# A change to a kernel

A Trainium2 kernel in Tile for eight cores. Each change is traced through the code before it is run; then its result is given, and at the end why.

## The inputs

From the reference program:

~~~python
kernel_name = 'mk_metaformer_d1_conv_nhwc96_18c720'
~~~

The reference program's inputs, by name, type and shape, before any split over the cores:

~~~text
x: bfloat16 [8, 128, 128, 96]
L0_conv_w1: bfloat16 [192, 96]
L0_conv_soa1_scale: bfloat16 [1]
L0_conv_soa1_bias: bfloat16 [1]
L0_conv_cw0: bfloat16 [16, 9, 192, 2]
L0_conv_cw1: bfloat16 [8, 4, 192, 2]
L0_conv_cw2: bfloat16 [24, 13, 192, 2]
L0_conv_sp_w: bfloat16 [48, 96]
L0_conv_bn_gamma: bfloat16 [48]
L0_conv_bn_beta: bfloat16 [48]
L0_conv_bn_mean: bfloat16 [48]
L0_conv_bn_var: bfloat16 [48]
L0_conv_fc1: bfloat16 [36, 144]
L0_conv_mlp_scale: bfloat16 [1]
L0_conv_mlp_bias: bfloat16 [1]
L0_conv_fc2: bfloat16 [576, 36]
L0_conv_w2: bfloat16 [96, 192]
L0_ffn_W1: bfloat16 [384, 96]
L0_ffn_b1: bfloat16 [384]
L0_ffn_W2: bfloat16 [96, 384]
L0_ffn_b2: bfloat16 [96]
~~~

## The kernel

This version passes the check below.

~~~python
import numpy as np
import ml_dtypes
from concourse import mybir, bass
from concourse.libnrt import PhysicalAddress, get_dma_mask_from_physical, logical_to_physical_core_id
A = mybir.AluOpType
AF = mybir.ActivationFunctionType
BF = mybir.dt.bfloat16
F32 = mybir.dt.float32
F16 = mybir.dt.float16
U16 = mybir.dt.uint16
ET = mybir.EngineType
AX = mybir.AxisListType
MAGIC = float(2 ** 31)
N = 128
SCALES = [(16, 9), (8, 4), (24, 13)]
LK = list(range(1, 64)) + [0, 64]
def input_shard_spec():
    return {"x": (("core_a", "core_b", "hbm"), None, None, None)}
def _cubic(t, a=-0.75):
    t = abs(t)
    if t <= 1.0:
        return (a + 2) * t ** 3 - (a + 3) * t ** 2 + 1.0
    if t < 2.0:
        return a * t ** 3 - 5 * a * t ** 2 + 8 * a * t - 4 * a
    return 0.0
def _rmat(old, new):
    m = np.zeros((new, old), np.float64)
    for j in range(new):
        s = j * (old - 1) / (new - 1) if new > 1 else 0.0
        f = int(np.floor(s))
        for k in range(-1, 3):
            m[j, min(max(f + k, 0), old - 1)] += _cubic(s - (f + k))
    return m
def _tables():
    k = np.arange(N)
    ang = 2 * np.pi * np.outer(k, k) / N
    C, S = np.cos(ang), np.sin(ang)
    lk = np.array(LK)
    FH = np.concatenate([C[:, lk], -S[:, 1:64]], 1) / N
    FWr = np.concatenate([C, -S], 1)
    FWi = np.concatenate([S, C], 1)
    IH = np.zeros((N, N))
    for p in range(65):
        IH[p] = (1 if LK[p] in (0, 64) else 2) * C[LK[p]] / N
    for p in range(65, 128):
        IH[p] = -2 * S[p - 64] / N
    R = np.zeros((N, 2, N))
    E = np.zeros((3, N))
    off = 0
    for s, (_, b) in enumerate(SCALES):
        Rw = _rmat(b, 65)
        for j in range(b):
            for base in (0, 64):
                rp, rn = base + off + j, base + 26 + off + j
                E[s, rp] = E[s, rn] = 1
                for kw in range(N):
                    if kw <= 64:
                        w = 0.5 if kw in (0, 64) else 1.0
                        R[rp, :, kw] = w * Rw[kw, j]
                    v = 0.5 * Rw[kw, j] if kw in (0, 64) else (Rw[N - kw, j] if kw > 64 else 0.0)
                    R[rn, 0, kw], R[rn, 1, kw] = v, -v
        off += b
    tab = np.concatenate([FH, FWr, FWi, C, -S, IH, R.reshape(N, 256), np.eye(N)], 1)
    perm = LK + list(range(127, 64, -1))
    rht = np.zeros((24, 3, N))
    for s, (a, _) in enumerate(SCALES):
        rht[:a, s] = _rmat(a, N)[perm].T
    return (tab.astype(ml_dtypes.bfloat16), rht.reshape(24, 3 * N).astype(ml_dtypes.bfloat16),
            E.reshape(1, 3 * N).astype(ml_dtypes.bfloat16), np.eye(N).astype(np.float16))
def kernel(tc, ins, outs):
    nc = tc.nc
    out = outs[0]
    x = ins["x"][0]
    P = {k[len("L0_"):]: v[:] for k, v in ins.items() if k != "x"}
    V, S, G, T = nc.vector, nc.scalar, nc.gpsimd, nc.tensor
    tab_d, rht_d, sel_d, id16_d = [nc.inline_tensor(a, f"tab{i}") for i, a in enumerate(_tables())]
    def evac(eng, o, i):
        if eng is S:
            S.copy(o, i)
        else:
            V.tensor_copy(o, i)
    with tc.sbuf_pool(name="cst", bufs=1) as cp, tc.sbuf_pool(name="big", bufs=1) as big, \
            tc.tile_pool(name="drm", bufs=1, space=bass.MemoryType.DRAM) as dp:
        xt = big.tile([128, 12288], BF, name="xt", offset=0)
        TR = big.tile([128, 33, 2, 192], BF, name="TR", offset=24576)
        Y = big.tile([128, 129 * 192], BF, name="Y", offset=49920)
        rr = big.tile([128, 240, 128], BF, name="rr", offset=99456)
        tab = cp.tile([128, 1408], BF, name="tab")
        FH0, FWr, FWi = tab[:, 0:128], tab[:, 128:384], tab[:, 384:640]
        IWc, IWs, IH = tab[:, 640:768], tab[:, 768:896], tab[:, 896:1024]
        R = tab[:, 1024:1280].rearrange("p (c k) -> p c k", c=2)
        ID = tab[:, 1280:1408]
        id16 = cp.tile([128, 128], F16, name="id16")
        sel = cp.tile([1, 3, 128], BF, name="sel")
        ones = cp.tile([128, 128], BF, name="ones")
        w1sp = cp.tile([97, 240], BF, name="w1sp")
        w2A = cp.tile([128, 96], BF, name="w2A")
        w2B = cp.tile([128, 192], BF, name="w2B")
        w2C = cp.tile([128, 96], BF, name="w2C")
        W1T = cp.tile([96, 3, 128], F16, name="W1T")
        W2T = cp.tile([128, 3, 96], F16, name="W2T")
        b1 = cp.tile([128, 3], F32, name="b1")
        b2 = cp.tile([128, 96], F16, name="b2")
        f1a = cp.tile([96, 36], BF, name="f1a")
        f1b = cp.tile([48, 36], BF, name="f1b")
        f2 = cp.tile([36, 576], BF, name="f2")
        sc = cp.tile([128, 4], F32, name="sc")
        FHs = cp.tile([128, 128], BF, name="FHs")
        r2 = cp.tile([128, 192], BF, name="r2")
        TT = [cp.tile([128, 2, 2, 384], BF, name=f"TT{i}") for i in range(3)]
        xnT = [cp.tile([97, 2048], BF, name=f"xnT{i}") for i in range(2)]
        gacc = cp.tile([96, 16], F32, name="gacc")
        eps = cp.tile([128, 2], F32, name="eps")
        Td = dp.tile([128, 26, 2, 192], BF, name="Td")
        class Over:
            def __init__(self, at, end):
                self.at, self.end = at, end
            def tile(self, shape, dt, name):
                t = big.tile(shape, dt, name=name, offset=self.at)
                self.at += -(-int(np.prod(shape[1:])) * (4 if dt == F32 else 2) // 64) * 64
                assert self.at <= self.end
                return t
        def w3(ap, c=96):
            return ap.rearrange("p (w c) -> p w c", c=c)
        def ln_stats(pool, src, nw, ei, want_mean):
            st = pool.tile([128, nw, 6], F32, name="st")
            for w in range(nw):
                V.bn_stats(st[:, w, :], src[:, w * 96:(w + 1) * 96])
            sm = pool.tile([128, 4, nw], F32, name="sm")
            me, mo, qe, qo = st[:, :, 1], st[:, :, 4], st[:, :, 2], st[:, :, 5]
            V.tensor_tensor(sm[:, 0], me, mo, A.subtract)
            V.tensor_tensor(sm[:, 1], qe, qo, A.add)
            V.tensor_tensor(sm[:, 0], sm[:, 0], sm[:, 0], A.mult)
            V.scalar_tensor_tensor(sm[:, 1], sm[:, 0], 24.0, sm[:, 1], A.mult, A.add)
            S.activation(sm[:, 2], sm[:, 1], AF.Sqrt, bias=eps[:, ei:ei + 1], scale=1.0 / 96)
            if want_mean:
                V.tensor_tensor(sm[:, 3], me, mo, A.add)
                V.tensor_scalar(sm[:, 3], sm[:, 3], 0.5, None, A.mult)
            V.reciprocal(sm[:, 2], sm[:, 2])
            return sm
        def quant(o, i):
            V.tensor_scalar(o.bitcast(U16), i.bitcast(U16), MAGIC, MAGIC, A.add, A.subtract)
        wp = Over(49920, 99456)
        ms = tc.manual_schedule
        with tc.sbuf_pool(name="s1", bufs=2) as sp, tc.psum_pool(name="p1t", bufs=2) as pt, \
                tc.psum_pool(name="p1", bufs=2) as pz, tc.psum_pool(name="p1s", bufs=1) as pa, ms():
            w1n = wp.tile([96, 2, 97], BF, name="w1n")
            spn = wp.tile([48, 97], BF, name="spn")
            bn = wp.tile([48, 4], BF, name="bn")
            W1n = wp.tile([128, 3, 96], BF, name="W1n")
            W2n = wp.tile([96, 384], BF, name="W2n")
            b1n = wp.tile([128, 3], BF, name="b1n")
            b2n = wp.tile([1, 96], BF, name="b2n")
            f1n = wp.tile([36, 144], BF, name="f1n")
            f2n = wp.tile([96, 6, 36], BF, name="f2n")
            w2n = wp.tile([96, 192], BF, name="w2n")
            scn = wp.tile([1, 4], BF, name="scn")
            rht = wp.tile([24, 3, 128], BF, name="rht")
            cw = [wp.tile([a, b, 192, 2], BF, name=f"cw{s}") for s, (a, b) in enumerate(SCALES)]
            SP = nc.sync
            S.dma_start(out=w1n[:, :, 0:96], in_=P["conv_w1"].rearrange("(j p) c -> p j c", p=96))
            S.dma_start(out=spn[:, 0:96], in_=P["conv_sp_w"][:, :])
            for i, k in enumerate(("gamma", "beta", "mean", "var")):
                S.dma_start(out=bn[:, i:i + 1], in_=P["conv_bn_" + k].unsqueeze(1))
            xf = x.rearrange("h w c -> h (w c)")
            def load(q):
                SP.dma_start(out=xt[:, q * 1536:(q + 1) * 1536], in_=xf[:, q * 1536:(q + 1) * 1536])
            load(0)
            SP.dma_start(out=tab[:], in_=tab_d[:])
            load(1)
            SP.dma_start(out=rht[:], in_=rht_d[:].rearrange("a (s k) -> a s k", s=3))
            for s in range(3):
                SP.dma_start(out=cw[s][:], in_=P[f"conv_cw{s}"])
            for q in range(2, 8):
                load(q)
            SP.dma_start(out=f1n[:], in_=P["conv_fc1"][:, :])
            SP.dma_start(out=f2n[:], in_=P["conv_fc2"].rearrange("(j p) c -> p j c", p=96))
            for i, k in enumerate(("conv_soa1_scale", "conv_soa1_bias", "conv_mlp_scale", "conv_mlp_bias")):
                SP.dma_start(out=scn[:, i:i + 1], in_=P[k].unsqueeze(0))
            SP.dma_start(out=sel[:], in_=sel_d[:].rearrange("o (s k) -> o s k", s=3))
            SP.dma_start(out=w2n[:], in_=P["conv_w2"][:, :])
            SP.dma_start(out=W1n[:], in_=P["ffn_W1"].rearrange("(j p) c -> p j c", p=128))
            SP.dma_start(out=W2n[:], in_=P["ffn_W2"][:, :])
            SP.dma_start(out=b1n[:], in_=P["ffn_b1"].rearrange("(j p) -> p j", p=128))
            SP.dma_start(out=b2n[:], in_=P["ffn_b2"].unsqueeze(0))
            SP.dma_start(out=id16[:], in_=id16_d[:])
            V.memset(eps[:, 0:1], 1e-6)
            V.memset(eps[:, 1:2], 1e-5)
            V.memset(ones[:], 1.0)
            for t in xnT:
                G.memset(t[96:97, :], 1.0)
            sps = pa.tile([1, 384], F32, name="sps")
            def wps(shape=(128, 384), dt=F32):
                return pa.tile(list(shape), dt, name="wps")
            def tr(o, i, idt):
                k, m = i.shape
                ps = wps((128, 128), i.dtype)
                T.transpose(ps[0:m, 0:k], i, idt[0:k, 0:k])
                V.tensor_copy(o, ps[0:m, 0:k])
            mn = wp.tile([96, 4], F32, name="mn")
            bf = wp.tile([48, 4], F32, name="bf")
            ab = wp.tile([48, 3], F32, name="ab")
            Ts = wp.tile([128, 26, 2, 192], BF, name="Ts")
            W1h = wp.tile([128, 3, 96], F16, name="W1h")
            W2h = wp.tile([96, 384], F16, name="W2h")
            bh = wp.tile([128, 4], F16, name="bh")
            b2h = wp.tile([1, 96], F16, name="b2h")
            on16 = wp.tile([1, 128], F16, name="on16")
            w2p = wp.tile([96, 128], BF, name="w2p")
            def prep_w1():
                V.tensor_reduce(mn[:, 0:2], w1n[:, :, 0:96], AX.X, A.add)
                V.memset(w1n[:, :, 96:97], 0.0)
                V.tensor_scalar(mn[:, 0:2], mn[:, 0:2], 1.0 / 96, None, A.mult)
                for j in range(2):
                    V.tensor_scalar(w1n[:, j, 0:96], w1n[:, j, 0:96], mn[:, j:j + 1], None, A.subtract)
                V.tensor_copy(bf[:], bn[:])
                S.activation(ab[:, 0:1], bf[:, 3:4], AF.Sqrt, bias=eps[0:48, 1:2])
                V.tensor_reduce(ab[:, 2:3], spn[:, 0:96], AX.X, A.add)
                V.tensor_scalar(ab[:, 2:3], ab[:, 2:3], 1.0 / 96, None, A.mult)
                V.reciprocal(ab[:, 0:1], ab[:, 0:1])
                V.tensor_tensor(ab[:, 0:1], ab[:, 0:1], bf[:, 0:1], A.mult)
                V.tensor_tensor(ab[:, 1:2], ab[:, 0:1], bf[:, 2:3], A.mult)
                V.tensor_tensor(ab[:, 1:2], bf[:, 1:2], ab[:, 1:2], A.subtract)
                V.tensor_scalar(spn[:, 0:96], spn[:, 0:96], ab[:, 2:3], ab[:, 0:1], A.subtract, A.mult)
                V.tensor_copy(spn[:, 96:97], ab[:, 1:2])
                for j in range(2):
                    tr(w1sp[:, j * 96:(j + 1) * 96], w1n[:, j, :], ID)
                tr(w1sp[:, 192:240], spn[:], ID)
            sj = [(s, j) for s, (a, b) in enumerate(SCALES) for j in range(b)]
            def filt(n0, n, eng):
                ps = pz.tile([128, 2, 512], F32, name="zp")
                for i in range(n):
                    s, j = sj[n0 + i]
                    T.matmul(ps[:, i, 0:384], rht[0:SCALES[s][0], s, :], cw[s][:, j].rearrange("a m c -> a (m c)"),
                             start=True, stop=True)
                evac(eng, Ts[:, n0:n0 + n], ps[:, 0:n, 0:384].rearrange("p j (m c) -> p j c m", c=2))
            def filt_out():
                SP.dma_start(out=Td[:], in_=Ts[:])
                Tsrc = Td[:].rearrange("k b c m -> b k c m")
                def rows(i0, n):
                    return Tsrc[:, i0:i0 + 2 * n - 1:2]
                SP.dma_start(out=TR[0:26, 0:33], in_=rows(0, 33))
                SP.dma_start(out=TR[26:52, 0:32], in_=rows(65, 32))
                SP.dma_start(out=TR[26:52, 32:33], in_=rows(64, 1))
                SP.dma_start(out=TR[64:90, 0:32], in_=rows(1, 32))
                SP.dma_start(out=TR[90:116, 0:31], in_=rows(66, 31))
                SP.dma_start(out=TR[90:116, 31:32], in_=rows(63, 1))
            def prep_small():
                ps = wps()
                T.matmul(ps[:, 0:4], ones[0:1, :], scn[:], start=True, stop=True)
                V.tensor_copy(sc[:], ps[:, 0:4])
                V.tensor_scalar(FHs[:], FH0, sc[:, 0:1], None, A.mult)
                V.tensor_reduce(mn[0:36, 2:3], f1n[:, 0:96], AX.X, A.add)
                V.tensor_scalar(mn[0:36, 2:3], mn[0:36, 2:3], 1.0 / 96, None, A.mult)
                V.tensor_scalar(f1n[:, 0:96], f1n[:, 0:96], mn[0:36, 2:3], None, A.subtract)
                tr(f1a[:], f1n[:, 0:96], ID)
                tr(f1b[:], f1n[:, 96:144], ID)
            def prep_f2(j0):
                for j in range(j0, j0 + 3):
                    tr(f2[:, j * 96:(j + 1) * 96], f2n[:, j, :], ID)
            def prep_w2():
                for i in range(3):
                    G.memset(TT[i][:], 0.0)
                V.memset(w2B[:], 0.0)
                V.tensor_copy(w2p[:, 0:64], w2n[:, 128:192])
                V.tensor_copy(w2p[:, 64:128], w2n[:, 0:64])
                tr(w2A[:], w2n[:, 0:128], ID)
                tr(w2C[:], w2n[:, 64:192], ID)
                ps = wps((128, 128), BF)
                T.transpose(ps[:, 0:96], w2p[:], ID[0:96, 0:96])
                V.tensor_copy(w2B[0:64, 0:96], ps[0:64, 0:96])
                V.tensor_copy(w2B[64:128, 96:192], ps[64:128, 0:96])
            def prep_ffn():
                V.tensor_copy(W1h[:], W1n[:])
                quant(W1h[:], W1h[:])
                V.tensor_copy(W2h[:], W2n[:])
                quant(W2h[:], W2h[:])
                V.tensor_copy(bh[:, 0:3], b1n[:])
                quant(bh[:, 0:3], bh[:, 0:3])
                V.tensor_copy(b1[:], bh[:, 0:3])
                V.tensor_copy(b2h[:], b2n[:])
                quant(b2h[:], b2h[:])
                V.memset(on16[:], 1.0)
                ps = wps()
                T.matmul(ps[:, 0:96], on16[:], b2h[:], start=True, stop=True)
                V.tensor_copy(b2[:], ps[:, 0:96])
            def prep_ffn2():
                for j in range(3):
                    tr(W1T[:, j, :], W1h[:, j, :], id16)
                    tr(W2T[:, j, :], W2h[:, j * 128:(j + 1) * 128], id16)
            xns, sms = {}, {}
            def s_norm(q):
                xs = xt[:, q * 1536:(q + 1) * 1536]
                sm = ln_stats(sp, xs, 16, 0, False)
                xn = xns[q] = sp.tile([128, 1536], BF, name="xn")
                G.tensor_tensor(w3(xn[:]), w3(xs), sm[:, 2].unsqueeze(2).to_broadcast([128, 16, 96]), A.mult)
            def s_tr(q):
                xn, xT = xns.pop(q), xnT[q % 2]
                for hf in range(2):
                    tp = pt.tile([96, 1024], BF, name="tp")
                    for w in range(8):
                        ww = hf * 8 + w
                        T.transpose(tp[:, w * 128:(w + 1) * 128], xn[:, ww * 96:(ww + 1) * 96], ID)
                    S.activation(xT[0:96, hf * 1024:(hf + 1) * 1024], tp[:], AF.Copy,
                                 accum_out=gacc[:, q * 2 + hf:q * 2 + hf + 1])
            def s_z(q):
                xT = xnT[q % 2]
                for w4 in range(4):
                    zp = pz.tile([128, 4, 256], F32, name="zp")
                    for j in range(4):
                        w = w4 * 4 + j
                        T.matmul(zp[:, j, 0:240], xT[:, w * 128:(w + 1) * 128], w1sp[:], start=True, stop=True)
                    w0 = q * 16 + w4 * 4
                    S.activation(rr[:, :, w0:w0 + 4].rearrange("p m w -> p w m"), zp[:, :, 0:240], AF.Relu)
            def s_sq(q):
                for h in range(2):
                    w0 = q * 16 + h * 8
                    T.matmul(sps[:], ones[:, 0:1], rr[:, 192:240, w0:w0 + 8],
                             start=(q == 0 and h == 0), stop=(q == 7 and h == 1))
                for eng, a, b in ((V, 0, 144), (G, 144, 192)):
                    sq = rr[:, a:b, q * 16:(q + 1) * 16]
                    eng.tensor_tensor(sq, sq, sq, A.mult)
            s_norm(0)
            prep_w1()
            s_norm(1)
            for i in range(13):
                filt(2 * i, 2, S if i % 2 else V)
            s_tr(0)
            filt_out()
            bgs = {1: prep_small, 2: lambda: prep_f2(0), 3: lambda: prep_f2(3), 4: prep_w2, 5: prep_ffn, 6: prep_ffn2}
            for k in range(8):
                if k < 6:
                    s_norm(k + 2)
                s_z(k)
                if k < 7:
                    s_tr(k + 1)
                s_sq(k)
                if k in bgs:
                    bgs[k]()
            gs = cp.tile([96, 2], F32, name="gs")
            gb = cp.tile([96, 1], BF, name="gb")
            sf = cp.tile([1, 48], F32, name="sf")
            sb = cp.tile([1, 48], BF, name="sb")
            ss = cp.tile([48, 1], BF, name="ss")
            V.tensor_reduce(gs[:, 0:1], gacc[:], AX.X, A.add)
            V.tensor_scalar(gb[:], gs[:, 0:1], 1.0 / 16384, None, A.mult)
            V.tensor_reduce(sf[:], sps[:].rearrange("o (m w) -> o m w", w=8), AX.X, A.add)
            V.tensor_scalar(sb[:], sf[:], 1.0 / 16384, None, A.mult)
            st_ = wps()
            T.matmul(st_[0:48, 0:1], sb[:], ones[0:1, 0:1], start=True, stop=True)
            V.tensor_copy(ss[:], st_[0:48, 0:1])
            hp = wps()
            T.matmul(hp[0:36, 0:1], f1a[:], gb[:], start=True, stop=False)
            T.matmul(hp[0:36, 0:1], f1b[:], ss[:], start=False, stop=True)
            hm = cp.tile([36, 2], F32, name="hm")
            hb = cp.tile([36, 1], BF, name="hb")
            V.tensor_scalar(hm[:, 0:1], hp[0:36, 0:1], 0.0, None, A.max)
            V.tensor_tensor(hm[:, 1:2], hm[:, 0:1], hm[:, 0:1], A.mult)
            V.tensor_scalar(hb[:], hm[:, 1:2], sc[0:36, 2:3], sc[0:36, 3:4], A.mult, A.add)
        lg = cp.tile([1, 3, 192], F32, name="lg")
        mx = cp.tile([1, 192], F32, name="mx")
        rb = cp.tile([1, 3, 192], BF, name="rb")
        bc = lambda ap: ap.unsqueeze(1).to_broadcast([1, 3, 192])
        Yv = Y[:, 0:128 * 192].rearrange("p (k m) -> p m k", m=192)
        with tc.psum_pool(name="p2", bufs=3, reuse_waits="tile") as pp, \
                tc.psum_pool(name="p2r", bufs=1, reuse_waits="tile") as pr, ms():
            def route0():
                G.memset(Y[:, 128 * 192:129 * 192], 0.0)
                lp = pr.tile([128, 2, 512], F32, name="lp")
                for s in range(3):
                    T.matmul(lp[0:1, s // 2, (s % 2) * 192:(s % 2) * 192 + 192], hb[:], f2[:, s * 192:(s + 1) * 192],
                             start=True, stop=True)
                V.tensor_copy(lg[:, 0:2], lp[0:1, 0, 0:384].rearrange("o (s m) -> o s m", s=2))
                V.tensor_copy(lg[:, 2], lp[0:1, 1, 0:192])
            def route1():
                V.tensor_tensor(mx[:], lg[:, 0], lg[:, 1], A.max)
                V.tensor_tensor(mx[:], mx[:], lg[:, 2], A.max)
                V.tensor_tensor(lg[:], lg[:], bc(mx[:]), A.subtract)
                S.activation(lg[:], lg[:], AF.Exp)
            def route2():
                V.tensor_tensor(mx[:], lg[:, 0], lg[:, 1], A.add)
                V.tensor_tensor(mx[:], mx[:], lg[:, 2], A.add)
                V.reciprocal(mx[:], mx[:])
                V.tensor_tensor(rb[:], lg[:], bc(mx[:]), A.mult)
            def route3():
                rp = pr.tile([128, 2, 512], F32, name="lp")
                for s in range(3):
                    T.matmul(rp[:, 0, 0:192], sel[:, s, :], rb[:, s, :], start=(s == 0), stop=(s == 2))
                V.tensor_copy(r2[:], rp[:, 0, 0:192])
            route = {2: route0, 5: route1, 9: route2, 13: route3}
            for mg in range(24):
                yp = pp.tile([128, 8, 128], F32, name="yp")
                for j in range(8):
                    T.matmul(yp[:, j, :], rr[:, mg * 8 + j, :], FHs[:], start=True, stop=True)
                evac(S if mg % 2 else V, Yv[:, mg * 8:mg * 8 + 8, :], yp[:])
                if mg in route:
                    route[mg]()
            dc = Y[:, 63 * 192:64 * 192]
            V.tensor_scalar(dc, dc, sc[:, 1:2], None, A.add)
        U = big.tile([128, 96, 194], BF, name="U", offset=99456)
        Vt = big.tile([128, 12288], BF, name="Vt", offset=24576)
        with tc.sbuf_pool(name="s3", bufs=2) as sp, tc.psum_pool(name="px", bufs=3) as px, \
                tc.psum_pool(name="pg", bufs=3) as pg, tc.psum_pool(name="pu", bufs=2) as pu:
            ov = Over(136704, 160896)
            XGP = [[ov.tile([128, 6, 2, 128], BF, name=f"{n}{i}") for n in ("Xs", "Gs", "PA")] for i in range(2)]
            st = {}
            def f_tt(gi):
                np_ = 2 if gi < 16 else 1
                tt = TT[gi % 3]
                V.tensor_tensor(tt[0:52, 0:np_, :, 0:192], TR[0:52, 2 * gi:2 * gi + np_],
                                r2[0:52].unsqueeze(1).unsqueeze(1).to_broadcast([52, np_, 2, 192]), A.mult)
                if np_ == 2:
                    G.tensor_tensor(tt[64:116, :, :, 192:384], TR[64:116, 2 * gi:2 * gi + 2],
                                    r2[64:116].unsqueeze(1).unsqueeze(1).to_broadcast([52, 2, 2, 192]), A.mult)
            def f_x(gi):
                nq = 6 if gi < 16 else 2
                tt = TT[gi % 3]
                Xs, Gs, PA = XGP[gi % 2]
                for q2 in range(nq // 2):
                    gp = pg.tile([128, 2, 2, 128], F32, name="gp")
                    xp = px.tile([128, 2, 256], F32, name="xp")
                    for j in range(2):
                        q = q2 * 2 + j
                        p2, ty = q // 3, q % 3
                        for c in range(2):
                            T.matmul(gp[:, j, c, :], tt[:, p2, c, ty * 128:(ty + 1) * 128], R[:, c, :], start=True, stop=True)
                        Q = gi * 6 + q
                        im = Q <= 94
                        T.matmul(xp[:, j, :], Y[:, 128 * Q:128 * Q + 128], FWr, start=True, stop=not im)
                        if im:
                            T.matmul(xp[:, j, :], Y[:, 12480 + 128 * Q:12480 + 128 * Q + 128], FWi, start=False, stop=True)
                    S.copy(Gs[:, q2 * 2:q2 * 2 + 2], gp[:])
                    evac(V if q2 == 1 else S, Xs[:, q2 * 2:q2 * 2 + 2].rearrange("p q c k -> p q (c k)"), xp[:])
            def f_z(gi):
                nq = 6 if gi < 16 else 2
                Xs, Gs, PA = XGP[gi % 2]
                PB = sp.tile([128, 6, 2, 128], BF, name="PB")
                Zr = sp.tile([128, 6, 128], BF, name="Zr")
                Zi = sp.tile([128, 6, 128], BF, name="Zi")
                n = slice(0, nq)
                V.tensor_tensor(PB[:, n, 0], Xs[:, n, 0], Gs[:, n, 1], A.mult)
                V.tensor_tensor(PB[:, n, 1], Xs[:, n, 1], Gs[:, n, 0], A.mult)
                G.tensor_tensor(Zi[:, n], PB[:, n, 0], PB[:, n, 1], A.add)
                V.tensor_tensor(PA[:, n], Xs[:, n], Gs[:, n], A.mult)
                V.tensor_tensor(Zr[:, n], PA[:, n, 0], PA[:, n, 1], A.subtract)
                st[gi] = (Zr, Zi)
            def f_u(gi):
                np_ = 2 if gi < 16 else 1
                Zs = st.pop(gi)
                for p2 in range(np_):
                    g = 2 * gi + p2
                    up = pu.tile([128, 2, 192], F32, name="up")
                    for ri, Z in enumerate(Zs):
                        T.matmul(up[:, ri, :], Z[:, 3 * p2 + 1, :], w2B[:], start=True, stop=False)
                        T.matmul(up[:, ri, 0:96], Z[:, 3 * p2, :], w2A[:], start=False, stop=(g == 32))
                        if g < 32:
                            T.matmul(up[:, ri, 96:192], Z[:, 3 * p2 + 2, :], w2C[:], start=False, stop=True)
                    nj = 2 if g < 32 else 1
                    uv = U[:, :, 2 * g:2 * g + 130].rearrange("p c (r s) -> p r s c", r=2)[:, :, 0:nj, :]
                    S.copy(uv, up[:].rearrange("p r (j c) -> p r j c", j=2)[:, :, 0:nj, :])
                    if g < 32:
                        V.tensor_scalar(U[:, :, 130 + 2 * g:132 + 2 * g].rearrange("p c s -> p s c"),
                                        up[:, 0, :].rearrange("p (j c) -> p j c", j=2), -1.0, None, A.mult)
            with ms():
                f_tt(0)
                f_tt(1)
                f_x(0)
                for k in range(17):
                    if k + 2 < 17:
                        f_tt(k + 2)
                    if k + 1 < 17:
                        f_x(k + 1)
                    if k:
                        f_u(k - 1)
                    f_z(k)
                f_u(16)
        Vv = Vt[:].rearrange("p (w c) -> p c w", c=96)
        with tc.psum_pool(name="p4", bufs=4, reuse_waits="tile") as pp, ms():
            for cg in range(12):
                vp = pp.tile([128, 8, 128], F32, name="vp")
                for j in range(8):
                    c = cg * 8 + j
                    T.matmul(vp[:, j, :], U[:, c, 0:128], IWc, start=True, stop=False)
                    T.matmul(vp[:, j, :], U[:, c, 65:193], IWs, start=False, stop=True)
                evac(S if cg % 2 else V, Vv[:, cg * 8:cg * 8 + 8, :], vp[:])
        NL = 3
        lofs = [49920, 49920 + 21504, 99456]
        lands = [big.tile([128, 7, 1536], BF, name=f"land{i}", offset=lofs[i]) for i in range(NL)]
        outf = out[:].rearrange("b h w c -> b h (w c)")
        with tc.sbuf_pool(name="s5", bufs=2) as sp, tc.sbuf_pool(name="s5o", bufs=2) as so, \
                tc.psum_pool(name="pt", bufs=1, reuse_waits="tile") as pt, \
                tc.psum_pool(name="ptt", bufs=2, reuse_waits="tile") as ptt, \
                tc.psum_pool(name="ph", bufs=2, reuse_waits="tile") as ph, ms():
            ov = Over(120960, 160896)
            n1 = ov.tile([128, 1536], F32, name="n1")
            xqTs = [ov.tile([96, 2048], F16, name=f"xqT{i}") for i in range(2)]
            hqs = [ov.tile([128, 3, 2048], F16, name=f"hq{i}") for i in range(2)]
            sms, xqs, ots, ccs = {}, {}, {}, {}
            def cols(q):
                return slice(q * 1536, (q + 1) * 1536)
            def g_t(q):
                for i in range(3):
                    s1 = slice(q * 1536 + i * 512, q * 1536 + (i + 1) * 512)
                    tps = ptt.tile([128, 512], F32, name="tps")
                    T.matmul(tps[:], IH, Vt[:, s1], start=True, stop=False)
                    T.matmul(tps[:], ID, xt[:, s1], start=False, stop=True)
                    S.copy(xt[:, s1], tps[:])
            def g_norm(q):
                tx = xt[:, cols(q)]
                sm = ln_stats(sp, tx, 16, 1, True)
                xq = xqs[q] = sp.tile([128, 1536], F16, name="xq")
                G.tensor_tensor(w3(n1[:]), w3(tx), sm[:, 3].unsqueeze(2).to_broadcast([128, 16, 96]), A.subtract)
                G.tensor_tensor(w3(xq[:]), w3(n1[:]), sm[:, 2].unsqueeze(2).to_broadcast([128, 16, 96]), A.mult)
            def g_tr(q):
                xq, xqT = xqs.pop(q), xqTs[q % 2]
                quant(xq[:], xq[:])
                for hf in range(2):
                    tp = pt.tile([96, 1024], F16, name="tp")
                    for w in range(8):
                        ww = hf * 8 + w
                        T.transpose(tp[:, w * 128:(w + 1) * 128], xq[:, ww * 96:(ww + 1) * 96], id16[:])
                    V.tensor_copy(xqT[:, hf * 1024:(hf + 1) * 1024], tp[:])
            def g_h(q):
                xqT, hq = xqTs[q % 2], hqs[q % 2]
                for j in range(3):
                    for hf in range(2):
                        hp = ph.tile([128, 1024], F32, name="hp")
                        for i in range(2):
                            o = hf * 1024 + i * 512
                            T.matmul(hp[:, i * 512:(i + 1) * 512], W1T[:, j, :], xqT[:, o:o + 512], start=True, stop=True)
                        S.copy(hq[:, j, hf * 1024:(hf + 1) * 1024], hp[:])
                    V.tensor_scalar(hq[:, j], hq[:, j], b1[:, j:j + 1], 0.0, A.add, A.max)
                    quant(hq[:, j], hq[:, j])
            def g_y(q):
                hq = hqs[q % 2]
                y16 = sp.tile([128, 1536], F16, name="y16")
                ot = ots[q] = so.tile([128, 1536], BF, name="ot")
                for w4 in range(4):
                    yp = pt.tile([128, 4, 96], F32, name="yp")
                    for i in range(4):
                        w = w4 * 4 + i
                        for j in range(3):
                            T.matmul(yp[:, i, :], hq[:, j, w * 128:(w + 1) * 128], W2T[:, j, :],
                                     start=(j == 0), stop=(j == 2))
                    S.copy(w3(y16[:])[:, w4 * 4:w4 * 4 + 4], yp[:])
                V.tensor_tensor(w3(y16[:]), w3(y16[:]), b2[:].unsqueeze(1).to_broadcast([128, 16, 96]), A.add)
                G.tensor_tensor(ot[:], y16[:], xt[:, cols(q)], A.add)
            def g_send(q):
                land, ot, sl = lands[q % NL], ots.pop(q), cols(q)
                with tc.collective(replica_groups=[list(range(8))], shared_outs=[land[:]], sems=1,
                                   alternate_barrier_sems=True) as cc:
                    for arm in tc.SwitchCoreId([ET.Pool, ET.SP], n=128):
                        r = arm.logical % 8
                        phys = lambda k: logical_to_physical_core_id(arm.logical - r + k, arm.node_id_4, trn_type="TRN2")
                        root = phys(0)
                        if r == 0:
                            cc.wait_entry_barrier(synchronizes=[land[:]])
                            inc = sum(bin(get_dma_mask_from_physical(phys(k), root)).count("1") for k in range(1, 8))
                            cc.wait_inc(cc.sems[0], inc, acquire=[land[:]])
                            nc.sync.dma_start(out=outf[0][:, sl], in_=ot[:])
                            for b in range(1, 8):
                                nc.sync.dma_start(out=outf[b][:, sl], in_=land[:, b - 1, :])
                        else:
                            pa_ = PhysicalAddress.from_phys(root, node_id=arm.node_id_4)
                            cc.remote_dma(land[:, r - 1, :], ot[:], remote_sem=cc.sems[0], pid=pa_.pnc,
                                          routing_id=pa_.rid, dma_engine_mask=get_dma_mask_from_physical(arm.pa.phys, root))
            NQ = 8
            stages = [g_t, g_norm, g_tr, g_h, g_y, g_send]
            ns = len(stages)
            for k in range(NQ + ns - 1):
                for s_ in range(ns - 1, -1, -1):
                    if 0 <= k - s_ < NQ:
                        stages[s_](k - s_)
~~~

## The check

Each version is built for the chip and then run in the instruction-level simulator with its race detector on. The run must end, and the outputs must be finite and agree with the reference within bounds. A version can fail by a data race, a semaphore race, a deadlock, NaN or inf, wrong values, a read of memory that it has not written, or a refusal by the build. The simulator fills memory that was never written with NaN and refuses most reads of bytes that still belong to an earlier tile. Tile gives a tile its slot at its first write; tiles of one tag take their slots in the order in which the code first writes them, while other ready work may be reordered; a deadlock over slots is found when the kernel is built.

## Change 1, to the kernel above

~~~diff
--- before.py
+++ after.py
@@ -142,7 +142,7 @@
             V.tensor_scalar(o.bitcast(U16), i.bitcast(U16), MAGIC, MAGIC, A.add, A.subtract)
         wp = Over(49920, 99456)
         ms = tc.manual_schedule
-        with tc.sbuf_pool(name="s1", bufs=2) as sp, tc.psum_pool(name="p1t", bufs=2) as pt, \
+        with tc.sbuf_pool(name="s1", bufs=3) as sp, tc.psum_pool(name="p1t", bufs=2) as pt, \
                 tc.psum_pool(name="p1", bufs=2) as pz, tc.psum_pool(name="p1s", bufs=1) as pa, ms():
             w1n = wp.tile([96, 2, 97], BF, name="w1n")
             spn = wp.tile([48, 97], BF, name="spn")
@@ -192,11 +192,15 @@
             sps = pa.tile([1, 384], F32, name="sps")
             def wps(shape=(128, 384), dt=F32):
                 return pa.tile(list(shape), dt, name="wps")
-            def tr(o, i, idt):
-                k, m = i.shape
-                ps = wps((128, 128), i.dtype)
-                T.transpose(ps[0:m, 0:k], i, idt[0:k, 0:k])
-                V.tensor_copy(o, ps[0:m, 0:k])
+            def trs(idt, ins_, o):
+                k = ins_[0].shape[0]
+                at, m = 0, max(i.shape[1] for i in ins_)
+                ps = wps((128, 768), idt.dtype)
+                for i in ins_:
+                    T.transpose(ps[0:i.shape[1], at:at + k], i, idt[0:k, 0:k])
+                    at += k
+                yield
+                V.tensor_copy(o, ps[0:m, 0:at])
             mn = wp.tile([96, 4], F32, name="mn")
             bf = wp.tile([48, 4], F32, name="bf")
             ab = wp.tile([48, 3], F32, name="ab")
@@ -223,9 +227,11 @@
                 V.tensor_tensor(ab[:, 1:2], bf[:, 1:2], ab[:, 1:2], A.subtract)
                 V.tensor_scalar(spn[:, 0:96], spn[:, 0:96], ab[:, 2:3], ab[:, 0:1], A.subtract, A.mult)
                 V.tensor_copy(spn[:, 96:97], ab[:, 1:2])
+                ps = wps((128, 768), BF)
                 for j in range(2):
-                    tr(w1sp[:, j * 96:(j + 1) * 96], w1n[:, j, :], ID)
-                tr(w1sp[:, 192:240], spn[:], ID)
+                    T.transpose(ps[0:97, j * 96:(j + 1) * 96], w1n[:, j, :], ID[0:96, 0:96])
+                T.transpose(ps[0:97, 192:240], spn[:], ID[0:48, 0:48])
+                V.tensor_copy(w1sp[:], ps[0:97, 0:240])
             sj = [(s, j) for s, (a, b) in enumerate(SCALES) for j in range(b)]
             def filt(n0, n, eng):
                 ps = pz.tile([128, 2, 512], F32, name="zp")
@@ -253,90 +259,145 @@
                 V.tensor_reduce(mn[0:36, 2:3], f1n[:, 0:96], AX.X, A.add)
                 V.tensor_scalar(mn[0:36, 2:3], mn[0:36, 2:3], 1.0 / 96, None, A.mult)
                 V.tensor_scalar(f1n[:, 0:96], f1n[:, 0:96], mn[0:36, 2:3], None, A.subtract)
-                tr(f1a[:], f1n[:, 0:96], ID)
-                tr(f1b[:], f1n[:, 96:144], ID)
-            def prep_f2(j0):
-                for j in range(j0, j0 + 3):
-                    tr(f2[:, j * 96:(j + 1) * 96], f2n[:, j, :], ID)
+                yield
+                yield from trs(ID, [f1n[:, 0:96]], f1a[:])
+                yield from trs(ID, [f1n[:, 96:144]], f1b[:])
+            def prep_f2():
+                yield from trs(ID, [f2n[:, j, :] for j in range(6)], f2[:])
             def prep_w2():
                 for i in range(3):
                     G.memset(TT[i][:], 0.0)
                 V.memset(w2B[:], 0.0)
                 V.tensor_copy(w2p[:, 0:64], w2n[:, 128:192])
                 V.tensor_copy(w2p[:, 64:128], w2n[:, 0:64])
-                tr(w2A[:], w2n[:, 0:128], ID)
-                tr(w2C[:], w2n[:, 64:192], ID)
-                ps = wps((128, 128), BF)
-                T.transpose(ps[:, 0:96], w2p[:], ID[0:96, 0:96])
-                V.tensor_copy(w2B[0:64, 0:96], ps[0:64, 0:96])
-                V.tensor_copy(w2B[64:128, 96:192], ps[64:128, 0:96])
+                ps = wps((128, 768), BF)
+                for i, a in enumerate((w2n[:, 0:128], w2n[:, 64:192], w2p[:])):
+                    T.transpose(ps[:, i * 96:(i + 1) * 96], a, ID[0:96, 0:96])
+                yield
+                V.tensor_copy(w2A[:], ps[:, 0:96])
+                V.tensor_copy(w2C[:], ps[:, 96:192])
+                V.tensor_copy(w2B[0:64, 0:96], ps[0:64, 192:288])
+                V.tensor_copy(w2B[64:128, 96:192], ps[64:128, 192:288])
             def prep_ffn():
+                V.tensor_copy(bh[:, 0:3], b1n[:])
+                V.tensor_copy(b2h[:], b2n[:])
                 V.tensor_copy(W1h[:], W1n[:])
+                V.tensor_copy(W2h[:], W2n[:])
+                quant(bh[:, 0:3], bh[:, 0:3])
+                quant(b2h[:], b2h[:])
                 quant(W1h[:], W1h[:])
-                V.tensor_copy(W2h[:], W2n[:])
                 quant(W2h[:], W2h[:])
-                V.tensor_copy(bh[:, 0:3], b1n[:])
-                quant(bh[:, 0:3], bh[:, 0:3])
                 V.tensor_copy(b1[:], bh[:, 0:3])
-                V.tensor_copy(b2h[:], b2n[:])
-                quant(b2h[:], b2h[:])
                 V.memset(on16[:], 1.0)
                 ps = wps()
                 T.matmul(ps[:, 0:96], on16[:], b2h[:], start=True, stop=True)
+                yield
                 V.tensor_copy(b2[:], ps[:, 0:96])
-            def prep_ffn2():
-                for j in range(3):
-                    tr(W1T[:, j, :], W1h[:, j, :], id16)
-                    tr(W2T[:, j, :], W2h[:, j * 128:(j + 1) * 128], id16)
+                yield from trs(id16, [W1h[:, j, :] for j in range(3)], W1T[:].rearrange("p j k -> p (j k)"))
+                yield from trs(id16, [W2h[:, j * 128:(j + 1) * 128] for j in range(3)], W2T[:].rearrange("p j k -> p (j k)"))
             xns, sms = {}, {}
-            def s_norm(q):
-                xs = xt[:, q * 1536:(q + 1) * 1536]
-                sm = ln_stats(sp, xs, 16, 0, False)
+            def s_stats(q):
+                st = sp.tile([128, 16, 6], F32, name="st")
+                sm = sms[q] = sp.tile([128, 3, 16], F32, name="sm")
+                for w in range(16):
+                    V.bn_stats(st[:, w, :], xt[:, q * 1536 + w * 96:q * 1536 + (w + 1) * 96])
+                me, mo, qe, qo = st[:, :, 1], st[:, :, 4], st[:, :, 2], st[:, :, 5]
+                V.tensor_tensor(sm[:, 0], me, mo, A.subtract)
+                V.tensor_tensor(sm[:, 1], qe, qo, A.add)
+                yield
+                V.tensor_tensor(sm[:, 0], sm[:, 0], sm[:, 0], A.mult)
+                yield
+                V.scalar_tensor_tensor(sm[:, 1], sm[:, 0], 24.0, sm[:, 1], A.mult, A.add)
+                yield
+                S.activation(sm[:, 2], sm[:, 1], AF.Sqrt, bias=eps[:, 0:1], scale=1.0 / 96)
+                yield
+                V.reciprocal(sm[:, 2], sm[:, 2])
                 xn = xns[q] = sp.tile([128, 1536], BF, name="xn")
-                G.tensor_tensor(w3(xn[:]), w3(xs), sm[:, 2].unsqueeze(2).to_broadcast([128, 16, 96]), A.mult)
-            def s_tr(q):
-                xn, xT = xns.pop(q), xnT[q % 2]
-                for hf in range(2):
-                    tp = pt.tile([96, 1024], BF, name="tp")
-                    for w in range(8):
-                        ww = hf * 8 + w
-                        T.transpose(tp[:, w * 128:(w + 1) * 128], xn[:, ww * 96:(ww + 1) * 96], ID)
-                    S.activation(xT[0:96, hf * 1024:(hf + 1) * 1024], tp[:], AF.Copy,
-                                 accum_out=gacc[:, q * 2 + hf:q * 2 + hf + 1])
-            def s_z(q):
+                G.tensor_tensor(w3(xn[:]), w3(xt[:, q * 1536:(q + 1) * 1536]),
+                                sm[:, 2].unsqueeze(2).to_broadcast([128, 16, 96]), A.mult)
+            def s_tr(q, hf):
+                xn, xT = xns[q], xnT[q % 2]
+                tp = pt.tile([96, 1024], BF, name="tp")
+                for w in range(8):
+                    ww = hf * 8 + w
+                    T.transpose(tp[:, w * 128:(w + 1) * 128], xn[:, ww * 96:(ww + 1) * 96], ID)
+                S.activation(xT[0:96, hf * 1024:(hf + 1) * 1024], tp[:], AF.Copy,
+                             accum_out=gacc[:, q * 2 + hf:q * 2 + hf + 1])
+            def s_z(q, w4):
                 xT = xnT[q % 2]
-                for w4 in range(4):
-                    zp = pz.tile([128, 4, 256], F32, name="zp")
-                    for j in range(4):
-                        w = w4 * 4 + j
-                        T.matmul(zp[:, j, 0:240], xT[:, w * 128:(w + 1) * 128], w1sp[:], start=True, stop=True)
-                    w0 = q * 16 + w4 * 4
-                    S.activation(rr[:, :, w0:w0 + 4].rearrange("p m w -> p w m"), zp[:, :, 0:240], AF.Relu)
-            def s_sq(q):
+                zp = pz.tile([128, 4, 256], F32, name="zp")
+                for j in range(4):
+                    w = w4 * 4 + j
+                    T.matmul(zp[:, j, 0:240], xT[:, w * 128:(w + 1) * 128], w1sp[:], start=True, stop=True)
+                w0 = q * 16 + w4 * 4
+                S.activation(rr[:, :, w0:w0 + 4].rearrange("p m w -> p w m"), zp[:, :, 0:240], AF.Relu)
+            def s_ctx(q):
                 for h in range(2):
                     w0 = q * 16 + h * 8
                     T.matmul(sps[:], ones[:, 0:1], rr[:, 192:240, w0:w0 + 8],
                              start=(q == 0 and h == 0), stop=(q == 7 and h == 1))
-                for eng, a, b in ((V, 0, 144), (G, 144, 192)):
-                    sq = rr[:, a:b, q * 16:(q + 1) * 16]
-                    eng.tensor_tensor(sq, sq, sq, A.mult)
-            s_norm(0)
+            def s_sq(q, eng, a, b):
+                sq = rr[:, a:b, q * 16:(q + 1) * 16]
+                eng.tensor_tensor(sq, sq, sq, A.mult)
+            def go(*gens):
+                for g in gens:
+                    if g is not None:
+                        next(g, None)
+            def norm(q, *between):
+                g = s_stats(q)
+                go(g)
+                for f in between:
+                    f()
+                    go(g)
+                for _ in range(5):
+                    go(g)
+            def bg():
+                for f in (prep_small, prep_f2, prep_w2, prep_ffn):
+                    yield from f()
+                    yield
+            norm(0)
+            for i in range(4):
+                filt(2 * i, 2, S)
             prep_w1()
-            s_norm(1)
-            for i in range(13):
-                filt(2 * i, 2, S if i % 2 else V)
-            s_tr(0)
-            filt_out()
-            bgs = {1: prep_small, 2: lambda: prep_f2(0), 3: lambda: prep_f2(3), 4: prep_w2, 5: prep_ffn, 6: prep_ffn2}
-            for k in range(8):
-                if k < 6:
-                    s_norm(k + 2)
-                s_z(k)
+            norm(1)
+            for i in range(4, 8):
+                filt(2 * i, 2, S)
+            s_tr(0, 0)
+            s_tr(0, 1)
+            norm(2)
+            filt(16, 2, S)
+            filt(18, 2, V)
+            bgs, more = bg(), [(20, S), (22, S), (24, V)]
+            for k in range(9):
                 if k < 7:
-                    s_tr(k + 1)
-                s_sq(k)
-                if k in bgs:
-                    bgs[k]()
+                    s_tr(k + 1, 0)
+                if k < 8:
+                    s_z(k, 0)
+                    s_z(k, 1)
+                if k < 7:
+                    s_tr(k + 1, 1)
+                if k < 8:
+                    s_z(k, 2)
+                    s_z(k, 3)
+                sqs = [lambda: None] * 3
+                if k:
+                    s_ctx(k - 1)
+                    s_sq(k - 1, G, 144, 192)
+                    sqs = [(lambda a=a: s_sq(k - 1, V, a, a + 48)) for a in (0, 48, 96)]
+                if k < 5:
+                    norm(k + 3, *sqs)
+                else:
+                    for f in sqs:
+                        f()
+                if k < 3:
+                    filt(more[k][0], 2, more[k][1])
+                    if k == 2:
+                        filt_out()
+                else:
+                    go(bgs)
+                go(bgs)
+            for _ in bgs:
+                pass
             gs = cp.tile([96, 2], F32, name="gs")
             gb = cp.tile([96, 1], BF, name="gb")
             sf = cp.tile([1, 48], F32, name="sf")
@@ -399,7 +460,7 @@
             V.tensor_scalar(dc, dc, sc[:, 1:2], None, A.add)
         U = big.tile([128, 96, 194], BF, name="U", offset=99456)
         Vt = big.tile([128, 12288], BF, name="Vt", offset=24576)
-        with tc.sbuf_pool(name="s3", bufs=2) as sp, tc.psum_pool(name="px", bufs=3) as px, \
+        with tc.sbuf_pool(name="s3", bufs=2) as sp, tc.sbuf_pool(name="s3z", bufs=3) as sz, tc.psum_pool(name="px", bufs=3) as px, \
                 tc.psum_pool(name="pg", bufs=3) as pg, tc.psum_pool(name="pu", bufs=2) as pu:
             ov = Over(136704, 160896)
             XGP = [[ov.tile([128, 6, 2, 128], BF, name=f"{n}{i}") for n in ("Xs", "Gs", "PA")] for i in range(2)]
@@ -430,13 +491,13 @@
                         if im:
                             T.matmul(xp[:, j, :], Y[:, 12480 + 128 * Q:12480 + 128 * Q + 128], FWi, start=False, stop=True)
                     S.copy(Gs[:, q2 * 2:q2 * 2 + 2], gp[:])
-                    evac(V if q2 == 1 else S, Xs[:, q2 * 2:q2 * 2 + 2].rearrange("p q c k -> p q (c k)"), xp[:])
+                    evac(S, Xs[:, q2 * 2:q2 * 2 + 2].rearrange("p q c k -> p q (c k)"), xp[:])
             def f_z(gi):
                 nq = 6 if gi < 16 else 2
                 Xs, Gs, PA = XGP[gi % 2]
                 PB = sp.tile([128, 6, 2, 128], BF, name="PB")
-                Zr = sp.tile([128, 6, 128], BF, name="Zr")
-                Zi = sp.tile([128, 6, 128], BF, name="Zi")
+                Zr = sz.tile([128, 6, 128], BF, name="Zr")
+                Zi = sz.tile([128, 6, 128], BF, name="Zi")
                 n = slice(0, nq)
                 V.tensor_tensor(PB[:, n, 0], Xs[:, n, 0], Gs[:, n, 1], A.mult)
                 V.tensor_tensor(PB[:, n, 1], Xs[:, n, 1], Gs[:, n, 0], A.mult)
@@ -468,11 +529,12 @@
                 for k in range(17):
                     if k + 2 < 17:
                         f_tt(k + 2)
+                    if k > 1:
+                        f_u(k - 2)
                     if k + 1 < 17:
                         f_x(k + 1)
-                    if k:
-                        f_u(k - 1)
                     f_z(k)
+                f_u(15)
                 f_u(16)
         Vv = Vt[:].rearrange("p (w c) -> p c w", c=96)
         with tc.psum_pool(name="p4", bufs=4, reuse_waits="tile") as pp, ms():
@@ -487,7 +549,7 @@
         lofs = [49920, 49920 + 21504, 99456]
         lands = [big.tile([128, 7, 1536], BF, name=f"land{i}", offset=lofs[i]) for i in range(NL)]
         outf = out[:].rearrange("b h w c -> b h (w c)")
-        with tc.sbuf_pool(name="s5", bufs=2) as sp, tc.sbuf_pool(name="s5o", bufs=2) as so, \
+        with tc.sbuf_pool(name="s5", bufs=2) as sp, tc.sbuf_pool(name="s5o", bufs=3) as so, \
                 tc.psum_pool(name="pt", bufs=1, reuse_waits="tile") as pt, \
                 tc.psum_pool(name="ptt", bufs=2, reuse_waits="tile") as ptt, \
                 tc.psum_pool(name="ph", bufs=2, reuse_waits="tile") as ph, ms():
@@ -545,29 +607,47 @@
                     S.copy(w3(y16[:])[:, w4 * 4:w4 * 4 + 4], yp[:])
                 V.tensor_tensor(w3(y16[:]), w3(y16[:]), b2[:].unsqueeze(1).to_broadcast([128, 16, 96]), A.add)
                 G.tensor_tensor(ot[:], y16[:], xt[:, cols(q)], A.add)
-            def g_send(q):
-                land, ot, sl = lands[q % NL], ots.pop(q), cols(q)
-                with tc.collective(replica_groups=[list(range(8))], shared_outs=[land[:]], sems=1,
-                                   alternate_barrier_sems=True) as cc:
-                    for arm in tc.SwitchCoreId([ET.Pool, ET.SP], n=128):
+            def g_collect(q):
+                cc, land, ot, sl = ccs.pop(q), lands[q % NL], ots.pop(q), cols(q)
+                for arm in tc.SwitchCoreId([ET.Pool, ET.SP], n=128):
+                    r = arm.logical % 8
+                    if r == 0:
+                        phys = lambda k: logical_to_physical_core_id(arm.logical - r + k, arm.node_id_4, trn_type="TRN2")
+                        inc = sum(bin(get_dma_mask_from_physical(phys(k), phys(0))).count("1") for k in range(1, 8))
+                        cc.wait_inc(cc.sems[0], inc, acquire=[land[:]])
+                        nc.sync.dma_start(out=outf[0][:, sl], in_=ot[:])
+                        for b in range(1, 8):
+                            nc.sync.dma_start(out=outf[b][:, sl], in_=land[:, b - 1, :])
+            def g_send(q, between):
+                land, ot = lands[q % NL], ots[q]
+                with tc.collective(replica_groups=[list(range(8))], shared_outs=[land[:]], sems=1, stream=q % 2) as cc:
+                    ccs[q] = cc
+                    between()
+                    for arm in tc.SwitchCoreId([ET.Pool], n=128):
                         r = arm.logical % 8
                         phys = lambda k: logical_to_physical_core_id(arm.logical - r + k, arm.node_id_4, trn_type="TRN2")
                         root = phys(0)
                         if r == 0:
                             cc.wait_entry_barrier(synchronizes=[land[:]])
-                            inc = sum(bin(get_dma_mask_from_physical(phys(k), root)).count("1") for k in range(1, 8))
-                            cc.wait_inc(cc.sems[0], inc, acquire=[land[:]])
-                            nc.sync.dma_start(out=outf[0][:, sl], in_=ot[:])
-                            for b in range(1, 8):
-                                nc.sync.dma_start(out=outf[b][:, sl], in_=land[:, b - 1, :])
                         else:
                             pa_ = PhysicalAddress.from_phys(root, node_id=arm.node_id_4)
                             cc.remote_dma(land[:, r - 1, :], ot[:], remote_sem=cc.sems[0], pid=pa_.pnc,
                                           routing_id=pa_.rid, dma_engine_mask=get_dma_mask_from_physical(arm.pa.phys, root))
             NQ = 8
-            stages = [g_t, g_norm, g_tr, g_h, g_y, g_send]
-            ns = len(stages)
-            for k in range(NQ + ns - 1):
-                for s_ in range(ns - 1, -1, -1):
-                    if 0 <= k - s_ < NQ:
-                        stages[s_](k - s_)
+            ok = lambda q: 0 <= q < NQ
+            for k in range(NQ + 6):
+                if ok(k - 2):
+                    g_tr(k - 2)
+                if ok(k - 3):
+                    g_h(k - 3)
+                if ok(k - 4):
+                    g_y(k - 4)
+                if ok(k):
+                    g_t(k)
+                if ok(k - 6):
+                    g_collect(k - 6)
+                norm = (lambda: g_norm(k - 1)) if ok(k - 1) else (lambda: None)
+                if ok(k - 5):
+                    g_send(k - 5, norm)
+                else:
+                    norm()
~~~

### Trace

1. Hunks in order.
 - s1 pool: `bufs=2` becomes 3 (tags st, sm, xn).
 - `tr` becomes the generator `trs`, with one `wps` tile of [128, 768] 2-byte elements. `prep_w1` packs three transposes into one such tile.
 - prep_small, prep_f2, prep_w2 and prep_ffn become generators that yield between PE and Vector work. prep_ffn2 folds into prep_ffn.
 - `s_norm` becomes `s_stats` plus `norm`. s_tr, s_z and s_sq are split, and `s_ctx` is new. The stage-1 loop runs k = 0..8.
 - Stage 3: new pool s3z, bufs=3 (Zr, Zi). The Xs evacuation is all on ScalarE, and `f_u` lags by two.
 - s5o: `bufs=2` becomes 3 (ot). The collective is split into `g_send` and `g_collect`, with `stream=q % 2`, and the stage order changes.

2. PSUM in stage 1. `tp` is 1024×2 = 2048 B, one bank, times 2. `zp` is 4096 B, two banks, times 2. `sps` and `wps` take one bank each. The sum is 2+4+1+1 = 8. The widened wps is 768×2 = 1536 B, still one bank.

3. Do the packed shapes match their destinations?
 - prep_w1: `w1n[:, j, :]` is [96, 97], giving output [97, 96] at columns 0 and 96; spn gives [97, 48] at 192. The copy of `ps[0:97, 0:240]` fills w1sp [97, 240].
 - f2: six [96, 36] inputs give m=36, at=576; f2 is [36, 576].
 - W1h: k=128, m=96, at=384, against W1T [96, 3×128]. W2h: k=96, m=128, at=288, against W2T [128, 3×96].
 - Every count is even and every start is word aligned, so paired 2-byte transpose writes land correctly.

4. Can the single wps slot deadlock across a yield? Only `bg()` holds one, and each tile's copy comes before the next `wps` inside the same generator. `norm`, `filt` and `s_z` take none. `for _ in bgs: pass` finishes the generator before `st_ = wps()`.

5. Does `norm` finish its generator? s_stats has four yields, so five `next` calls are needed. `norm(q)` makes 1+5, and with three betweens 1+3+5, so xn is always written. First trips: norm(0), norm(1), norm(2), then s_tr(0, 0) and s_tr(0, 1) after norm(1). At k=0, s_tr(1) reads xn 1 and norm(3) takes xn 0's slot of three, whose readers s_tr(0) are already written. At k=4, norm(7) takes the slot of xn 4, read by s_tr(4) at k=3. At k=7 and 8 there is no norm.

6. rr: s_z(k) writes its block, and at k+1 `s_ctx(k)` reads channels 192:240 while `s_sq` squares 0:192. The ranges are disjoint. At k=8 the block q=7 gets `stop`. filt covers n0 = 0..6, 8..14, 16, 18, 20, 22, 24, all 26, and `filt_out` follows n0=24 at k=2. The lambdas that capture k run in the same trip.

7. xnT: s_tr(k+1) writes xnT[(k+1)%2], last read by s_z(k-1), one trip earlier. That closes by tile dependencies.

8. Stage 3. f_tt(k+2) writes TT[(k+2)%3], last used by f_x(k-1). f_x(k+1) writes XGP[(k+1)%2], last read by f_z(k-1). At trip k, f_u(k-2) pops before f_z(k) writes, so at most two of the three Z slots are live. `f_u(15)` and `f_u(16)` close the tail. U columns are still written in ascending g.

9. Stage-5 rings. At trip k, g_y(k-4) writes ot before g_collect(k-6) reads its own on core 0. Live: k-6, k-5, k-4, so three slots are needed and `bufs=3` gives them. lands: collect(q) is at trip q+6 and send(q+3) at q+8, with an entry barrier that synchronizes land. xqT: g_tr(k-2) reuses the buffer read by g_h(k-4) a trip before. hq: g_h(k-3) reuses what g_y(k-5) read.

10. The collective's `wait_inc` is issued after its `with` has closed. Whether cc's semaphore stays reserved until then is the builder's business and is not printed. No verdict rests on it.

11. The third ot slot costs 3072 B per partition. Does it still fit? The fixed map: xt 24576, TR to 49920, Y to 99456, rr 240×128×2 = 61440 to 160896.

12. cst in bytes, each tile padded to 32: tab 2816, id16 256, sel 768, ones 256, w1sp 480, w2A 192, w2B 384, w2C 192, W1T 768, W2T 576, b1 32, b2 192, f1a 96, f1b 96, f2 1152, sc 32, FHs 256, r2 384: 8928. TT 3×3072 = 9216 gives 18144. xnT 2×4096 = 8192 gives 26336. gacc 64 and eps 32 give 26432. gs 32, gb 32, sf 192, sb 96, ss 32, hm 32, hb 32 give 26880. lg 2304, mx 768, rb 1152 give 31104.

13. s5: st 16×6×4 = 384, sm 4×16×4 = 256, xq 3072, y16 3072: 6784, times 2 = 13568. s5o: 3×3072 = 9216. Together 22784.

14. Total: 160896 + 31104 + 22784 = 214784. The Trainium skill's SBUF page gives 224 KiB active less 16 KiB of DMA-descriptor scratch, about 208 KiB, which is 212992. The excess is 1792 B. Before the change s5o held 6144, for a total of 211712, which fits with 1280 to spare, consistent with the passing code. Could something overlap? cst is open throughout, its names are distinct with `bufs=1`, and big's highest extent stays 160896 because rr was placed there. n1, xqT and hq already sit inside big through `Over(120960, 160896)`.

15. The other phases fit. Stage 1: 3×(384+192+3072) = 10944, below the 20992 free even with all of cst counted. Stage 3: PB 6144 plus Z 2×1536×3 = 9216 is 15360, also below 20992. Only the last phase goes over.

16. Weighing: the rings, shapes and banks close. The s5/s5o allocation exceeds the usable SBUF by 1792 B, and it would be met while building, before any run. The remaining doubt is whether the reserved scratch is the full 16 KiB in this build. If it is smaller, the riskiest access would be `wait_inc` after the collective closes. The forecast is a refusal for lack of space.

Verdict before the run: the build refuses it (chance of passing: 35 in 100).

### Result

The version was refused by the build.

~~~text
ValueError: Not enough space for pool "s5o" with 9 kb per partition, max_allocated=0 in MemoryType.SB. There was 7.09375 kb per partition left
Pool allocated at kernel.py:552
~~~

## Trying a fix

Steps 13 and 14 found this. The third `ot` slot makes `s5o` 3×3072 = 9216 B, the message's 9 kb; only 7.09375 kb, 7264 B, were left, so 1952 B are missing. Moving `y16`'s two slots out of `s5` supplies 6144 B and keeps three `ot` slots.

~~~diff
--- before.py
+++ after.py
@@ -558,4 +558,5 @@
             xqTs = [ov.tile([96, 2048], F16, name=f"xqT{i}") for i in range(2)]
             hqs = [ov.tile([128, 3, 2048], F16, name=f"hq{i}") for i in range(2)]
+            y16s = [big.tile([128, 1536], F16, name=f"y16{i}", offset=92928 + i * 3072) for i in range(2)]
             sms, xqs, ots, ccs = {}, {}, {}, {}
             def cols(q):
@@ -596,5 +597,5 @@
             def g_y(q):
                 hq = hqs[q % 2]
-                y16 = sp.tile([128, 1536], F16, name="y16")
+                y16 = y16s[q % 2]
                 ot = ots[q] = so.tile([128, 1536], BF, name="ot")
                 for w4 in range(4):
~~~

The gap from `land1`'s end at 92928 to `land2` at 99456 holds 6528 B; the two `y16s` end at 99072. With them gone from `s5`, 7264 + 6144 = 13408 B remain for 9216 B. The overlap with the dead `Y` is ordered by Tile, and q % 2 keeps the old ring. The space is safe; the main risk is a fault hidden so far, chiefly `wait_inc` issued after its collective has closed. Chance of passing: 72 in 100.

The patched version passed the check.

The run confirms that the space closes and shows that the refusal hid no later fault that the check finds; the patched version was not run on a chip. The patch cures the fault for the check. All three `ot` slots and every other line of the change stay. It gives up the gap's free bytes, and `y16` must now wait for the last uses of earlier tiles there. `xq`'s two slots, also 6144 B, could have moved instead.

## Why change 1 failed

The rule comes from the message: the pools of a phase must fit in what the pools still open there leave, and `big` counts up to the end of its highest placed tile, dead tiles and gaps included. Before the change a two-slot `so` protected these lines: it took 6144 B, and 1120 B stayed free. The map of `big` has a hole that the allocator does not hand to a pool, so a tile reaches it only by offset.

On a chip. The build refuses this version, so no program exists and nothing reaches a chip.

The trace in hindsight. The forecast of a refusal was right, and steps 11 to 14 decided it, by the real cause. Step 14's "The excess is 1792 B", repeated in step 16, is false: the pool lacked 1952 B. Its "with 1280 to spare" should be 1120 B. The listed tiles do add up to 31104 and 22784 B, so 160 B lie outside the printed count. The same 160 B are missing from step 15's "20992 free", which should be 7264 + 13568 = 20832 B; both comparisons there still hold. Step 5 places norm(2) before `s_tr(0, 0)` ("norm(0), norm(1), norm(2), then s_tr(0, 0)"); the code calls both `s_tr(0, ...)` before `norm(2)`, and the slot argument still holds. The result settles step 16's doubt about the reserve: the limit was no looser than assumed. The doubt of steps 10 and 16 about `wait_inc` after the `with` did not come true: the patched version passed with that split untouched.

To carry over. When a change adds a slot to a pool, add up in bytes every pool open in that phase, including constants whose last use was phases earlier, and compare the sum with the usable partition size.
